# A change to a kernel

A Trainium2 kernel in raw Bass. Each change is traced through the code before it is run; then its result is given, and at the end why.

## The inputs

From the reference program:

~~~python
kernel_name = 'mk_hybrid_d1_jaxref_r8_df8f7e'
~~~

The reference program's inputs, by name, type and shape:

~~~text
L0_attn_a_hidden_state: float32 [4, 512, 128]
L0_attn_a_Wq: float32 [128, 32]
L0_attn_a_bq: float32 [32]
L0_attn_a_Wk: float32 [128, 32]
L0_attn_a_bk: float32 [32]
L0_attn_a_Wv: float32 [128, 32]
L0_attn_a_bv: float32 [32]
L0_attn_a_Wg: float32 [128, 32]
L0_attn_a_bg: float32 [32]
L0_attn_a_Wo: float32 [32, 128]
L0_attn_a_bo: float32 [128]
L0_attn_b_in_proj_w: float32 [128, 512]
L0_attn_b_conv_w: float32 [256, 4]
L0_attn_b_conv_b: float32 [256]
L0_attn_b_x_proj_w: float32 [256, 40]
L0_attn_b_dt_proj_w: float32 [8, 256]
L0_attn_b_dt_proj_b: float32 [256]
L0_attn_b_A_log: float32 [256, 16]
L0_attn_b_D_skip: float32 [256]
L0_attn_b_out_proj_w: float32 [256, 128]
L0_ffn_Wqkv: float32 [6, 128, 3072]
L0_ffn_q_scale: float32 [6, 64]
L0_ffn_k_scale: float32 [6, 64]
L0_ffn_Wo: float32 [6, 1024, 128]
L0_ffn_ln_g: float32 [6, 128]
L0_ffn_ln_b: float32 [6, 128]
L0_ffn_W1: float32 [6, 128, 682]
L0_ffn_b1: float32 [6, 682]
L0_ffn_W2: float32 [6, 341, 128]
L0_ffn_b2: float32 [6, 128]
~~~

## The kernel

This version passes the check below. Parts that the changes do not touch are left out, as marked.

~~~python
import numpy as np
import concourse.bass as bass
from concourse import mybir
from contextlib import ExitStack
F32 = mybir.dt.float32
F32R = mybir.dt.float32r
BF16 = mybir.dt.bfloat16
I32 = mybir.dt.int32
ALU = mybir.AluOpType
ACT = mybir.ActivationFunctionType
AX = mybir.AxisListType
P = 128
B, T, D = 4, 512, 128
EPS = 1e-5
DEPTH, HEADS, DH, WIN = 6, 16, 64, 32
INNER = HEADS * DH
HP = HEADS // 2
QK_SCALE = 8.0
DI = int(D * 4 * 2 / 3)
DT_TILES = [(0, 128), (128, 128), (256, DI - 256)]
TILES = T // P
WPT = P // WIN
CH = 512
NCH = 3 * INNER // CH
HC = CH // DH
QKC = 2 * INNER // CH
WQ = 3 * INNER // 4
PHASE = DEPTH * B
RSQ_K = 8.0 / 3.0
RSQ_C = (2.0 * RSQ_K ** 3) ** 2
MAGIC = 0x5F3759DF
MASKED = -1e30
NVEC = 9
GK = 32
RING = 4
NST, DIN, RANK, CONV = 16, 256, 8, 4
XPW = RANK + 2 * NST
SHIFT = 2 * (CONV - 1)
LOG1P = [float(c) for c in np.polynomial.chebyshev.Chebyshev.interpolate(
    lambda e: np.log1p(e) / e, 9, domain=[0, 1]).convert(kind=np.polynomial.Polynomial).coef]
def cnt(it, per_unit, j, k=0):
    return it * (TILES * per_unit) + (per_unit * j + k)
def wait(eng, sem, value):
    if isinstance(value, int) and value <= 0:
        return
    eng.wait_ge(sem, value)
def build(nc, a):
    ctx = ExitStack()
    with ctx:
        def sb(name, shape, dt=F32):
            return ctx.enter_context(nc.sbuf_tensor(name, shape, dt))
        def sem(name):
            return ctx.enter_context(nc.semaphore(name))
        xm = sb("x_main", [P, B, T])
        xf = sb("x_ffn", [P, B, T + 1])
# ... lines 56 to 62 left out
        CONSTS = ((ident, "ident"), (center, "center"), (mean, "mean"), (onehot, "onehot"), (maskrow, "maskrow"))
# ... lines 64 to 69 left out
        psum = ctx.enter_context(nc.psum_tensor("psum", [P, 8, CH], F32))
# ... lines 71 to 80 left out
        lnc_mm, lnx_ev, lnv_mm, lnstd_done, ln_rs, ln_diag_done, ln_spread = (
            sem(n) for n in ("lnc_mm", "lnx_ev", "lnv_mm", "lnstd_done", "ln_rs", "ln_diag_done", "ln_spread"))
# ... lines 83 to 88 left out
        def fsb(name, shape, dt=F32):
            return fctx.enter_context(nc.sbuf_tensor(name, shape, dt))
# ... lines 91 to 100 left out
            m["xh"] = fsb("xs_hi", [P, 2, P], F32R)
            m["xl"] = fsb("xs_lo", [P, 2, P], F32R)
# ... lines 103 to 191 left out
        S = {n: sem(n) for n in (
# ... lines 193 to 198 left out
        ln_done = [sem("ln0_done"), S["stream"], sem("ln2_done"), sem("ln3_done")]
# ... lines 200 to 203 left out
                nc.tensor.wait_ge(S["xs_lo"], cnt(it, 1, u, 1))
                nc.tensor.wait_ge(S["wconv"], layer * B + B)
# ... lines 206 to 215 left out
            nc.tensor.matmul(proj_ps[c % 2], xl, wh, start=False, stop=True).then_inc(S["qkv_mm"], 1)
        def pe_qk_t(it, u, after, groups):
            for g in groups:
                nc.tensor.wait_ge(S["rot_done"], cnt(it, QKC, u, g + 1))
                if g >= 2:
                    nc.tensor.wait_ge(S["qkT_ev"], cnt(it, 4, u, g - 1))
                elif after:
                    nc.tensor.wait_ge(S["pT_ev"], cnt(it, 2, u - 2, g + 1))
                for i in range(4):
                    last = nc.tensor.transpose(tr_ps[g % 2][:, i * P:(i + 1) * P],
                                               m["qk"][:, u % 2, (4 * g + i) * P:(4 * g + i + 1) * P],
                                               ident[:, :])
                last.then_inc(S["qkT_mm"], 1)
# ... lines 229 to 241 left out
        def pe_scores(it, u, half):
            t = u % TILES
            if half == 0:
                nc.tensor.wait_ge(S["qkT_ev"], cnt(it, 4, u, 4))
                for g in range(2):
                    wait(nc.tensor, S["exp1_done" if g else "sub_done"], cnt(it, 1, u))
                    nc.tensor.matmul(s_ps[g], onehot[64 * g:64 * g + 64, 1 if t == 0 else 0, :],
                                     maskrow[64 * g:64 * g + 64, :], start=True, stop=False,
# ... lines 250 to 261 left out
        def pe_pv(it, u, half):
            for hp in range(4 * half, 4 * half + 4, 2):
                for w in range(WPT):
                    for j in range(2):
                        for par in range(2):
# ... lines 267 to 272 left out
                            if half == 1 and hp == 6 and w == WPT - 1 and j == 1:
                                last.then_inc(S["o_mm"], 1)
        def pe_pv_ready(it, u, mlp):
            nc.tensor.wait_ge(vp_sem[u % 2], it * 512 + 256 * (u // 2 + 1))
            nc.tensor.wait_ge(S["pT_ev"], cnt(it, 2, u, 2))
            wait(nc.tensor, S["d1_ev"], cnt(it, 1, u))
            if mlp:
                pe_pv_banks(it - 1, u)
        def pe_pv_banks(e, u):
            if u == 0:
                nc.tensor.wait_ge(S["xc_ev"], 2 * (e + 1))
                nc.tensor.wait_ge(S["logv_done"], e + 1)
            elif u == 1:
                nc.tensor.wait_ge(S["h_done"], 2 * e + 1)
            elif u == 2:
                nc.tensor.wait_ge(S["hidden_done"], e + 1)
            else:
                nc.tensor.wait_ge(S["stream"], B + e + 1)
        def pe_wo(it, u):
            t = u % TILES
            if t == 0:
                nc.tensor.wait_ge(S["wo_in"], ((it + u // TILES) // B + 1) * 16)
            nc.tensor.wait_ge(S["oT_ev"], cnt(it, 2, u, 2))
            for hp in range(HP):
                last = nc.tensor.matmul(o_ps[0][:, 0:P], m["wo"][:, hp, :], m["ot"][:, hp, :],
                                        start=(hp == 0), stop=(hp == HP - 1))
            last.then_inc(S["d1_mm"], 1)
        def pe_center(e):
            nc.tensor.wait_ge(S["d1_ev"], cnt(e, 1, TILES))
            nc.tensor.matmul(o_ps[0], center[:, :], xf[:, e % B, 0:T], start=True, stop=True).then_inc(S["d2_mm"], 1)
        def pe_var(e):
            nc.tensor.wait_ge(S["xc_ev"], 2 * (e + 1))
            nc.tensor.matmul(o_ps[1], mean[:, :], ln_sq[:, :], start=True, stop=True).then_inc(S["d3_mm"], 1)
# ... lines 306 to 318 left out
        def pe_down(e, added_):
            nc.tensor.wait_ge(S["d1_ev"], added_)
            nc.tensor.wait_ge(S["w2_in"], (e // B + 1) * 32)
            nc.tensor.wait_ge(S["hidden_done"], e + 1)
            for j, (_, n) in enumerate(DT_TILES):
                last = nc.tensor.matmul(o_ps[0], m["w2"][:n, j, :], m["h"][:n, j, :], start=(j == 0), stop=(j == 2))
            last.then_inc(S["d5_mm"], 1)
        def pe_body(it, mlp, ahead):
            for u in range(TILES):
                added_ = cnt(it, 1, u)
# ... lines 329 to 388 left out
        def act_square(it, u, c):
            nc.scalar.wait_ge(S["qkv_mm"], cnt(it, NCH, u, c + 1))
            wait(nc.scalar, S["red_done"], cnt(it, QKC, u, c - 1))
            nc.scalar.activation(m["sq"][:, c % 2, :], proj_ps[c % 2], ACT.Square).then_inc(S["sq_done"], 1)
        def act_v(it, u, c):
            nc.scalar.wait_ge(S["qkv_mm"], cnt(it, NCH, u, QKC + c + 1))
            if c == 0:
                wait(nc.scalar, vp_sem[u % 2], it * 512 + 256 * (u // 2))
                wait(nc.scalar, vp_sem[(u + 1) % 2], it * 512 + 256 * ((u - 1) // 2 + 1))
            nc.scalar.activation(
                m["v"][:, u % 2, :, 256 * c:256 * c + 256].rearrange("p a (i e) -> p i a e", e=DH),
                proj_ps[c % 2].rearrange("p (i a e) -> p i a e", a=2, e=DH), ACT.Copy).then_inc(S["v_ev"], 1)
        def act_out_t(it, u):
            nc.scalar.wait_ge(S["o_mm"], cnt(it, 2, u, 2))
            wait(nc.scalar, S["d1_mm"], cnt(it, 1, u))
            for g in range(2):
                nc.scalar.activation(m["ot"][:, 4 * g:4 * g + 4, :], o_ps[g].rearrange("p (i q) -> p i q", i=4), ACT.Copy)\
                    .then_inc(S["oT_ev"], 1)
        def act_qk_t(it, u, groups):
            t = u % TILES
            wait(nc.scalar, S["s_mm"], cnt(it, 2, u))
            for g in groups:
                nc.scalar.wait_ge(S["qkT_mm"], cnt(it, 4, u, g + 1))
                hp = 4 * (g % 2)
                out = (m["qt"][:, hp:hp + 4, :] if g < 2
                       else m["kt"][:, hp:hp + 4, WIN + t * P:WIN + (t + 1) * P])
                nc.scalar.activation(out, tr_ps[g % 2].rearrange("p (i q) -> p i q", i=4), ACT.Copy)\
                    .then_inc(S["qkT_ev"], 1)
        def act_probs_t(it, u):
            for g in range(2):
                nc.scalar.wait_ge(S["pT_mm"], cnt(it, 2, u, g + 1))
                wait(nc.scalar, S["o_mm"], cnt(it, 2, u - 1, 2))
                nc.scalar.activation(m["pt"][:, 4 * g:4 * g + 4, :], tr_ps[g].rearrange("p (i q) -> p i q", i=4),
                                     ACT.Copy).then_inc(S["pT_ev"], 1)
        def act_exp_odd(it, u):
            nc.scalar.wait_ge(S["max_done"], cnt(it, 1, u, 1))
            wait(nc.scalar, S["pT_mm"], cnt(it, 2, u))
            wait(nc.scalar, S["den_done"], cnt(it, 1, u))
            for hp in range(HP):
                last = nc.scalar.activation(m["p"][:, hp, 1, :], s_ps[1][:, 2 * WIN * hp:2 * WIN * (hp + 1)], ACT.Exp,
                                            bias=m["mx"][:, 1, hp:hp + 1],
                                            accum_out=m["den"][:, 1, hp:hp + 1])
            last.then_inc(S["exp1_done"], 1)
        def act_exp_even(it, u):
            nc.scalar.wait_ge(S["sub_done"], cnt(it, 1, u, 1))
            nc.scalar.activation(m["p"][:, :, 0, :], m["p"][:, :, 0, :], ACT.Exp)\
                .then_inc(S["exp0_done"], 1)
        def act_center(e):
            nc.scalar.wait_ge(S["d2_mm"], e + 1)
            wait(nc.scalar, S["xn1"], e)
            nc.scalar.activation(ln_xc[:, :], o_ps[0], ACT.Copy).then_inc(S["xc_ev"], 1)
            wait(nc.scalar, S["d5_mm"], e)
            nc.scalar.activation(ln_sq[:, :], o_ps[0], ACT.Square).then_inc(S["xc_ev"], 1)
        def act_rstd(e):
            nc.scalar.wait_ge(S["d3_mm"], e + 1)
            wait(nc.scalar, S["hidden_done"], e)
            nc.scalar.activation(ln_rstd[:, :], o_ps[1], ACT.Ln, bias=eps_t[:, :]).then_inc(S["logv_done"], 1)
            nc.scalar.wait_ge(S["logv_done"], e + 1)
            nc.scalar.activation(ln_rstd[:, :], ln_rstd[:, :], ACT.Exp, scale=-0.5).then_inc(S["rstd_done"], 1)
        def act_gelu(e, j):
            n = DT_TILES[j][1]
            nc.scalar.wait_ge(S["d4_mm"], 3 * e + j + 1)
            if j == 0:
                nc.scalar.wait_ge(S["vec_in"], (e // B + 1) * 16)
            if j == 0:
                wait(nc.scalar, S["hidden_done"], e)
            if j == 2:
                nc.scalar.wait_ge(S["h_done"], 2 * e + 1)
            nc.scalar.activation(m["gl"][:n, j % 2, :], o_ps[1][:n, :], ACT.Gelu,
                                 bias=m["vec"][:n, 5 + j:6 + j]).then_inc(S["gelu_done"], 1)
        def act_body(it, mlp, ahead):
            for u in range(TILES):
                proj, nxt = ahead or u + 2 < TILES, ahead or u + 1 < TILES
                if nxt:
                    act_qk_t(it, u + 1, (0, 1))
                if proj:
                    act_square(it, u + 2, 2)
                if nxt:
                    act_qk_t(it, u + 1, (2, 3))
                if proj:
                    act_square(it, u + 2, 3)
                if mlp and u == 0:
                    act_center(it - 1)
                if mlp and u in (1, 2):
                    act_gelu(it - 1, u - 1)
                act_probs_t(it, u)
                if proj:
                    act_v(it, u + 2, 0)
                if mlp and u == 0:
                    act_rstd(it - 1)
                if mlp and u == 2:
                    act_gelu(it - 1, 2)
                if mlp and u in (1, 2):
                    nc.scalar.preload_act_table_set("natural_log_exp_and_others")
                if proj:
                    act_v(it, u + 2, 1)
                if ahead or u + 3 < TILES:
                    act_square(it, u + 3, 0)
                if nxt:
                    act_exp_odd(it, u + 1)
                    act_exp_even(it, u + 1)
                act_out_t(it, u)
                if ahead or u + 3 < TILES:
                    act_square(it, u + 3, 1)
        def act_ffn(first):
            last = first + PHASE - 1
            for u in range(2):
                for c in range(QKC):
                    act_square(first, u, c)
                for c in range(2):
                    act_v(first, u, c)
            act_qk_t(first, 0, range(4))
            nc.scalar.preload_act_table_set("natural_log_exp_and_others")
            act_exp_odd(first, 0)
            act_exp_even(first, 0)
            act_square(first, 2, 0)
            act_square(first, 2, 1)
            act_body(first, False, True)
            if first == 0:
                act_body(1, True, True)
            with nc.scalar.Fori(max(first + 1, 2), last) as it:
                act_body(it, True, True)
            act_body(last, True, False)
            act_center(last)
            act_rstd(last)
            for j in range(3):
                act_gelu(last, j)
        V = nc.vector
        def dve_xs(it, u):
            t, b = u % TILES, (it + u // TILES) % B
            wait(V, S["qkv_mm"], cnt(it, NCH, u - 1))
            V.wait_ge(S["stream"], it + u // TILES + 1)
            src = xf[:, b, t * P:(t + 1) * P]
            V.tensor_scalar(m["xh"][:, u % 2, :], src, 1.0, None, ALU.mult).then_inc(S["xs_hi"], 1)
            V.wait_ge(S["xs_hi"], cnt(it, 1, u, 1))
            V.tensor_tensor(m["xl"][:, u % 2, :], src, m["xh"][:, u % 2, :].bitcast(F32), ALU.subtract)\
                .then_inc(S["xs_lo"], 1)
        def dve_tables(layer, half):
            V.wait_ge(S["qks_in"], (layer + 1) * 16)
            tiles = slice(2 * half, 2 * half + 2)
            wait(V, S["m_done"], (layer * B - 1) * (TILES * QKC) + (2 * half + 2) * QKC)
            V.tensor_tensor(m["rots"][:, tiles, :], m["rot"][:, tiles, :],
                            m["qks"][:, :].unsqueeze(1).to_broadcast([P, 2, 4 * DH]), ALU.mult)\
                .then_inc(S["rots_done"], 1)
        def dve_rotate(layer, j, u, chunks):
            it, t = layer * B + j, u % TILES
            if t % 2 == 0 and chunks[0] == 0:
                V.wait_ge(S["rots_done"], 2 * layer + (2 * ((j + u // TILES) // B) + t // 2 + 1))
            for c in chunks:
                o = 2 * DH * (c // 2)
                ps = proj_ps[c % 2].rearrange("p (h e) -> p h e", e=DH).unsqueeze(1).to_broadcast([P, 2, HC, DH])
                cos_sin = m["rots"][:, t, o:o + 2 * DH].rearrange("p (a e) -> p a e", a=2).unsqueeze(2)\
                    .to_broadcast([P, 2, HC, DH])
                V.wait_ge(S["sq_done"], cnt(it, QKC, u, c + 1))
                wait(V, S["add_done"], cnt(it, QKC, u, c - 1))
                V.tensor_tensor(m["mm"][:, c % 2, :, :].rearrange("p a (h e) -> p a h e", e=DH), ps, cos_sin, ALU.mult)\
                    .then_inc(S["m_done"], 1)
                V.tensor_reduce(m["ss"][:, HC * c:HC * c + HC],
                                m["sq"][:, c % 2, :].rearrange("p (h e) -> p h e", e=DH), AX.X, ALU.add)\
                    .then_inc(S["red_done"], 1)
        SEED, STEPS = 6, 4
        def dve_rnorm(it, u):
            n = [0]
            def link(ins):
                n[0] += 1
                ins.then_inc(S["seed"], 1)
                if n[0] < SEED:
                    V.wait_ge(S["seed"], cnt(it, SEED, u, n[0]))
            ss, hs, y, t_ = m["ss"][:, :], m["hs"][:, :], m["ny"][:, :], m["nt"][:, :]
            V.wait_ge(S["red_done"], cnt(it, QKC, u, QKC))
            wait(V, S["newton"], cnt(it, STEPS, u))
            link(V.tensor_scalar(hs, ss, 1e-24, -RSQ_C, ALU.max, ALU.mult))
            link(V.tensor_scalar(y.bitcast(I32), hs.bitcast(I32), -0.5, float(MAGIC - 2 ** 30), ALU.mult, ALU.add))
            link(V.tensor_tensor(t_, y, y, ALU.mult))
            link(V.tensor_tensor(ss, t_, hs, ALU.mult))
            link(V.scalar_tensor_tensor(t_, ss, 10.0 / 3.0, ss, ALU.add, ALU.mult))
            link(V.scalar_tensor_tensor(y, t_, 5.0, y, ALU.add, ALU.mult))
        def dve_softmax_in(it, u):
            V.wait_ge(S["s_mm"], cnt(it, 2, u, 2))
            wait(V, S["exp1_done"], cnt(it, 1, u))
            V.tensor_reduce(m["mx"][:, :, :], psum[:, 4:6, :].rearrange("p g (h k) -> p g h k", k=2 * WIN), AX.X, ALU.max,
                            negate=True).then_inc(S["max_done"], 1)
            V.wait_ge(S["max_done"], cnt(it, 1, u, 1))
            wait(V, S["pT_mm"], cnt(it, 2, u))
            wait(V, S["den_sum"], cnt(it, 1, u))
            V.tensor_tensor(m["p"][:, :, 0, :], s_ps[0].rearrange("p (h k) -> p h k", k=2 * WIN),
                            m["mx"][:, 0, :].unsqueeze(2).to_broadcast([P, HP, 2 * WIN]), ALU.add)\
                .then_inc(S["sub_done"], 1)
        def dve_den(it, u):
            V.wait_ge(S["exp0_done"], cnt(it, 1, u, 1))
            wait(V, S["den_done"], cnt(it, 1, u))
            V.tensor_reduce(m["den"][:, 0, :], m["p"][:, :, 0, :], AX.X, ALU.add).then_inc(S["den_sum"], 1)
            V.wait_ge(S["den_sum"], cnt(it, 1, u, 1))
            V.wait_ge(S["exp1_done"], cnt(it, 1, u, 1))
            wait(V, S["pn_done"], cnt(it, 2, u - 1))
            V.reciprocal(m["rden"][:, u % 2, :, :], m["den"][:, :, :]).then_inc(S["den_done"], 1)
        def stream(b):
            return ((slice(0, 64), xf[0:64, b, 0:T]), (slice(64, 128), xf[64:128, b, 1:1 + T]))
        def dve_wo(it, u):
            b, at = (it + u // TILES) % B, u % TILES * P
            V.wait_ge(S["d1_mm"], cnt(it, 1, u, 1))
            low, high = xf[0:64, b, at:at + P], xf[64:128, b, 1 + at:1 + at + P]
            V.tensor_tensor(low, o_ps[0][0:64, 0:P], low, ALU.add)
            V.tensor_tensor(high, o_ps[0][64:128, 0:P], high, ALU.add).then_inc(S["d1_ev"], 1)
        def dve_norm(e):
            V.wait_ge(S["vec_in"], (e // B + 1) * 16)
            V.wait_ge(S["rstd_done"], e + 1)
            wait(V, S["d4_mm"], 3 * e)
            V.scalar_tensor_tensor(m["xn"][:, :], ln_xc[:, :], m["vec"][:, 0:1], ln_rstd[:, :], ALU.mult, ALU.mult)\
                .then_inc(S["xn1"], 1)
            V.wait_ge(S["xn1"], e + 1)
            V.tensor_scalar(m["xn"][:, :], m["xn"][:, :], m["vec"][:, 1:2], None, ALU.add).then_inc(S["xn2"], 1)
        def dve_hidden(e, j):
            n = DT_TILES[j][1]
            V.wait_ge(S["gelu_done"], 3 * e + j + 1)
            wait(V, S["d5_mm"], e)
            V.scalar_tensor_tensor(m["h"][:n, j, :], o_ps[0][:n, :], m["vec"][:n, 2 + j:3 + j], m["gl"][:n, j % 2, :],
                                   ALU.add, ALU.mult).then_inc(S["hidden_done" if j == 2 else "h_done"], 1)
        def dve_down(e):
            V.wait_ge(S["d5_mm"], e + 1)
            V.wait_ge(S["d1_ev"], cnt(e, 1, TILES))
            for rows, x in stream(e % B):
                last_ = V.scalar_tensor_tensor(x, o_ps[0][rows, :], m["vec"][rows, 8:9], x, ALU.add, ALU.add)
            last_.then_inc(S["stream"], 1)
        def dve_body(layer, j, mlp, ahead, more):
            it = layer * B + j
            for u in range(TILES):
                proj, nxt, prev = ahead or u + 2 < TILES, ahead or u + 1 < TILES, mlp or u > 0
                if proj:
                    dve_rotate(layer, j, u + 2, (0,))
                dve_den(it, u)
                if proj:
                    dve_rotate(layer, j, u + 2, (1,))
                if prev:
                    dve_wo(it, u - 1)
                if ahead or u + 3 < TILES:
                    dve_xs(it, u + 3)
                if proj:
                    dve_rotate(layer, j, u + 2, (2, 3))
                if mlp and u == 2:
                    dve_hidden(it - 1, 1)
                if proj:
                    dve_rnorm(it, u + 2)
                if mlp and u == 1:
                    dve_hidden(it - 1, 0)
                if mlp and u == 3:
                    dve_down(it - 1)
                if mlp and u == 2:
                    dve_hidden(it - 1, 2)
                if nxt:
                    dve_softmax_in(it, u + 1)
                if mlp and u == 0:
                    dve_norm(it - 1)
                if u == 0 and more:
                    dve_weights(it)
                if u == 0 and ahead and j == B - 1:
                    dve_tables(layer + 1, 0)
                if u == 2 and ahead and j == B - 1:
                    dve_tables(layer + 1, 1)
        def dve_weights(it):
            k = it + B
            par, at = (k // 4) % 2, (k % 4) * WQ
            V.wait_ge(S["wstaged"], (k + 1) * 16)
            hi = m["wh"][:, par, bass.ds(at, WQ)]
            V.tensor_scalar(hi, m["wst"][:, 0, :], 1.0, None, ALU.mult).then_inc(S["whi_done"], 1)
            V.wait_ge(S["whi_done"], k + 1)
            V.tensor_tensor(m["wl"][:, par, bass.ds(at, WQ)], m["wst"][:, 0, :], hi.bitcast(F32), ALU.subtract)\
                .then_inc(S["wconv"], 1)
        def dve_ffn(first):
            last, layer = first + PHASE - 1, first // B
            dve_tables(layer, 0)
            dve_tables(layer, 1)
            dve_xs(first, 0)
            dve_xs(first, 1)
            dve_rotate(layer, 0, 0, range(QKC))
            dve_rnorm(first, 0)
            dve_xs(first, 2)
            dve_rotate(layer, 0, 1, range(QKC))
            dve_rnorm(first, 1)
            dve_softmax_in(first, 0)
            for j in range(B):
                dve_body(layer, j, j > 0, True, True)
            with nc.vector.Fori(layer + 1, layer + DEPTH - 1) as l:
                for j in range(B):
                    dve_body(l, j, True, True, True)
            for j in range(B):
                dve_body(layer + DEPTH - 1, j, True, j < B - 1, j < B - 1 or first == 0)
            dve_wo(last, 3)
            dve_norm(last)
            for j in range(3):
                dve_hidden(last, j)
            dve_down(last)
        G = nc.gpsimd
        def pool_newton(it, u):
            n = [0]
            def link(ins):
                n[0] += 1
                ins.then_inc(S["newton"], 1)
                G.wait_ge(S["newton"], cnt(it, STEPS, u, n[0]))
            y, t_ = m["ny"][:, :], m["nt"][:, :]
            G.wait_ge(S["seed"], cnt(it, SEED, u, SEED))
            wait(G, S["rot_done"], cnt(it, QKC, u - 1))
            link(G.tensor_tensor(t_, y, y, ALU.mult))
            link(G.tensor_tensor(t_, t_, m["hs"][:, :], ALU.mult))
            link(G.tensor_tensor(t_, t_, rsq_3kk[:, :], ALU.add))
            link(G.tensor_tensor(m["rn"][:, u % 2, :], y, t_, ALU.mult))
        def pool_probs(it, u):
            G.wait_ge(S["den_done"], cnt(it, 1, u, 1))
            for par in range(2):
                p = m["p"][:, :, par, :]
                G.tensor_tensor(p, p, m["rden"][:, u % 2, par, :].unsqueeze(2).to_broadcast([P, HP, 2 * WIN]), ALU.mult).then_inc(S["pn_done"], 1)
        def pool_rotate(it, u, norm):
            qk = m["qk"][:, u % 2, :]
            wait(G, S["qkT_mm"], cnt(it, 4, u - 1))
            for c in range(QKC):
                G.wait_ge(S["m_done"], cnt(it, QKC, u, c + 1))
                half = "p (h a e) -> p h a e"
                cos = m["mm"][:, c % 2, 0, :].rearrange(half, a=2, e=DH // 2)
                sin = m["mm"][:, c % 2, 1, :].rearrange(half, a=2, e=DH // 2)
                G.tensor_tensor(qk[:, c * CH:(c + 1) * CH].rearrange(half, a=2, e=DH // 2), cos, sin[:, :, ::-1, :], ALU.add)\
                    .then_inc(S["add_done"], 1)
                if norm and c == 0:
                    pool_probs(it, u - 2)
            pool_newton(it, u)
            for c in range(QKC):
                G.wait_ge(S["add_done"], cnt(it, QKC, u, c + 1))
                part = qk[:, c * CH:(c + 1) * CH].rearrange("p (h e) -> p h e", e=DH)
                G.tensor_tensor(part, part, m["rn"][:, u % 2, HC * c:HC * c + HC].unsqueeze(2)
                                .to_broadcast([P, HC, DH]), ALU.mult).then_inc(S["rot_done"], 1)
        def pool_ffn(first):
            last = first + PHASE - 1
            G.wait_ge(zeroed, 3)
            for u in range(2):
                pool_rotate(first, u, False)
            with nc.gpsimd.Fori(first, last) as it:
                for u in range(TILES):
                    pool_rotate(it, u + 2, True)
            for u in range(TILES):
                if u + 2 < TILES:
                    pool_rotate(last, u + 2, True)
                else:
                    pool_probs(last, u)
        SP = nc.sync
        def sp_pairs(it, u):
            t = u % TILES
            SP.wait_ge(S["v_ev"], cnt(it, 2, u, 2))
            wait(SP, S["o_mm"], (it * TILES + (u - 1)) * 2)
            for par in range(2):
                for half in range(2):
                    for w in range(WPT):
                        slot, src_w = u % 2, w if half else w - 1
                        if src_w < 0:
                            slot, src_w = ((u - 1) % 2, WPT - 1) if t else (slot, 0)
                        at = 64 * par + 32 * half
                        SP.dma_start(m["vp"][at:at + WIN, u % 2, w, :],
                                     m["v"][WIN * src_w:WIN * src_w + WIN, slot, par, :])\
                            .then_inc(vp_sem[u % 2], 16)
        def sp_weights(k):
            wait(SP, S["wconv"], k)
            SP.dma_start(m["wst"][:, 0, :], a["Wqkv"][(k // 4) % DEPTH, :, bass.ds((k % 4) * WQ, WQ)])\
                .then_inc(S["wstaged"], 16)
        def sp_scales(layer):
            wait(SP, S["rots_done"], 2 * layer)
            SP.dma_start(m["qks"][:, :], a["qk_scale"][layer % DEPTH, :, :].to_broadcast([P, 4 * DH]))\
                .then_inc(S["qks_in"], 16)
        def sp_wo(layer):
            wait(SP, S["d1_mm"], layer * B * TILES)
            SP.dma_start(m["wo"][:, :, :], a["Wo"][layer % DEPTH, :, :].rearrange("(h p) n -> p h n", p=P))\
                .then_inc(S["wo_in"], 16)
        def sp_w1(layer):
            wait(SP, S["d4_mm"], 3 * B * layer)
            SP.dma_start(m["w1"][:, :], a["W1"][layer % DEPTH, :, :]).then_inc(S["w1_in"], 16)
        def sp_w2(layer):
            l = layer % DEPTH
            wait(SP, S["d5_mm"], layer * B)
            SP.dma_start(m["w2"][:, 0:2, :], a["W2"][l, 0:2 * P, :].rearrange("(j p) n -> p j n", p=P))\
                .then_inc(S["w2_in"], 16)
            SP.dma_start(m["w2"][0:DI - 2 * P, 2, :], a["W2"][l, 2 * P:DI, :]).then_inc(S["w2_in"], 16)
            SP.wait_ge(S["stream"], B + layer * B)
            SP.dma_start(m["vec"][:, :], a["vectors"][l, :, :]).then_inc(S["vec_in"], 16)
        def sp_ffn(first):
# ... lines 770 to 774 left out
            for u in range(2):
                sp_pairs(first, u)
            def body(layer, j, fetch, ahead, more, scales):
                it = layer * B + j
                for u in range(TILES):
# ... lines 780 to 814 left out
        def act_ln(stage):
            n = stage * B
            for b in range(B):
                nc.scalar.wait_ge(lnc_mm, n + b + 1)
                if stage % 2:
                    for rows, x in stream(b):
                        last = nc.scalar.activation(x, psum[rows, b, :], ACT.Copy)
                    last.then_inc(lnx_ev, 1)
                else:
                    nc.scalar.activation(xf[:, b, 1:1 + T], psum[:, b, :], ACT.Copy).then_inc(lnx_ev, 1)
                if b >= 3:
                    nc.scalar.wait_ge(lnv_mm, n + b - 2)
                nc.scalar.activation(hidden[:, b % 3, :], psum[:, b, :], ACT.Square).then_inc(lnx_ev, 1)
            for b in range(B):
                nc.scalar.wait_ge(lnv_mm, n + b + 1)
                nc.scalar.activation(ln_cols[:, 0, b, :], psum[:, B + b, 0:TILES], ACT.Sqrt, bias=eps_t[:, :])\
                    .then_inc(lnstd_done, 1)
        def dve_ln(stage):
            n = stage * B
            def scale(b):
                V.wait_ge(ln_spread, n + b + 1)
                if stage % 2:
                    for rows, x in stream(b):
                        last = V.tensor_tensor(x, x, psum[rows, B + b, :], ALU.mult)
                    last.then_inc(ln_done[stage], 1)
                else:
                    V.tensor_tensor(xf[:, b, 1:1 + T], xf[:, b, 1:1 + T], psum[:, B + b, :], ALU.mult)\
                        .then_inc(ln_done[stage], 1)
            for b in range(B):
                V.wait_ge(lnstd_done, n + b + 1)
# ... lines 845 to 854 left out
        def dve_add(stage):
            V.wait_ge(S["stream"], B + PHASE * stage)
            for b in range(B):
                for rows, x in stream(b):
                    last = V.tensor_tensor(xm[rows, b, :], xm[rows, b, :], x, ALU.add)
                last.then_inc(x_ready, 1)
        GLA_IN = (("w", "gla_w"), ("b", "gla_b"), ("wo", "gla_wo"), ("bo", "gla_bo"), ("pick", "gla_pick"))
        def sp_gla(sp):
            for dst, name in GLA_IN:
                sp.dma_start(gb[dst][:], a[name]).then_inc(gs["in"], 16)
        def pe_gla():
            nc.tensor.wait_ge(gs["in"], 16 * len(GLA_IN))
            nc.tensor.wait_ge(ln_done[0], B)
            banks = [proj_ps[0], proj_ps[1], tr_ps[0], tr_ps[1]]
            for j in range(4):
# ... lines 870 to 876 left out
            def gather(v, r):
                nc.tensor.wait_ge(gs["sq"], v + 1)
                nc.tensor.wait_ge(gs["gather_sel"], v + 1)
                nc.tensor.matmul(s_ps[0], gb["gather"][:, r, :], gb["sq"][:, r, :], start=False, stop=False)\
                    .then_inc(gs["sum_mm"], 1)
            def spread(v, r, first=False):
                nc.tensor.wait_ge(gs["spread_sel"], v + 1)
                if not first:
                    nc.tensor.wait_ge(gs["kv"], v - 1)
                nc.tensor.matmul(proj_ps[r % 2], gb["spread"][:, r, :, :].rearrange("p b k -> p (b k)"), gb["v"][:, :],
                                 start=True, stop=True).then_inc(gs["vb_mm"], 1)
# ... lines 888 to 893 left out
            for v in range(GK - RING, GK):
                if v + 2 < GK:
                    spread(v + 2, (v + 2) % RING)
                gather(v, v % RING)
            nc.tensor.matmul(s_ps[0], gb["zero"][:, :], gb["v"][:, :], start=False, stop=True).then_inc(gs["sum_mm"], 1)
            nc.tensor.wait_ge(gs["o_ev"], 1)
            for b in range(B):
# ... lines 901 to 904 left out
        def act_gla():
            nc.scalar.wait_ge(gs["in"], 16 * len(GLA_IN))
            banks = [proj_ps[0], proj_ps[1], tr_ps[0], tr_ps[1]]
            for j, (dst, func) in enumerate((("q", ACT.Identity), ("k", ACT.Sigmoid), ("g", ACT.Sigmoid),
                                             ("v", ACT.Identity))):
                nc.scalar.wait_ge(gs["proj_mm"], j + 1)
                nc.scalar.activation(gb[dst][:, :], banks[j], func, bias=gb["b"][:, j:j + 1]).then_inc(gs["proj_ev"], 1)
            def select(v, r, first=False):
                if not first:
                    nc.scalar.wait_ge(gs["vb_mm"], v - (RING - 1))
                nc.scalar.activation(gb["spread"][:, r, :, :],
                                     ident[:, :].rearrange("p (b v) -> p b v", v=GK)[:, :, bass.ds(v, 1)]
                                     .to_broadcast([P, B, GK]), ACT.Copy).then_inc(gs["spread_sel"], 1)
                if not first:
                    nc.scalar.wait_ge(gs["sum_mm"], v - (RING - 1))
                nc.scalar.activation(gb["gather"][:, r, :], gb["pick"][:, bass.ds(4 * (GK - 1) - 4 * v, P)], ACT.Copy)\
                    .then_inc(gs["gather_sel"], 1)
# ... lines 922 to 927 left out
            nc.scalar.wait_ge(gs["sum_mm"], GK + 1)
            nc.scalar.activation(gb["o"][:, :], s_ps[0], ACT.Copy).then_inc(gs["o_ev"], 1)
        def dve_gla():
            V.memset(gb["zero"][:, :], 0.0).then_inc(gs["zero"], 1)
            V.wait_ge(gs["proj_ev"], 4)
            def one(v, r, first=False):
                V.wait_ge(gs["vb_mm"], v + 1)
                if not first:
                    V.wait_ge(gs["st"], v - (RING - 1))
                V.tensor_tensor(gb["kv"][:, r, :], proj_ps[r % 2], gb["k"][:, :], ALU.mult).then_inc(gs["kv"], 1)
                V.wait_ge(gs["kv"], v + 1)
                if not first:
                    V.wait_ge(gs["sq"], v - (RING - 1))
                V.tensor_tensor_scan(gb["st"][:, r, :], gb["g"][:, :], gb["kv"][:, r, :], 0.0, ALU.mult, ALU.add)\
                    .then_inc(gs["st"], 1)
# ... lines 943 to 951 left out
        def pool_gla():
            G.wait_ge(gs["proj_ev"], 4)
            def one(v, r, first=False):
                G.wait_ge(gs["st"], v + 1)
                if not first:
                    G.wait_ge(gs["sum_mm"], v - (RING - 1))
                G.tensor_tensor(gb["sq"][:, r, :], gb["st"][:, r, :], gb["q"][:, :], ALU.mult).then_inc(gs["sq"], 1)
            for r in range(RING):
                one(r, r, True)
            with nc.gpsimd.Fori(1, GK // RING) as i:
                for r in range(RING):
                    one(RING * i + r, r)
        MB_IN = (("win", "mb_in_w"), ("conv", "mb_conv"), ("cols", "mb_cols"), ("xw", "mb_x_w"), ("dtw", "mb_dt_w"),
                 ("alog", "mb_alog"), ("wout", "mb_out_w"), ("part", "mb_part"), ("bc", "mb_bc_pick"))
        def sp_mamba(sp):
            sp.wait_ge(x_ready, 3 * B)
            for dst, name in MB_IN:
                sp.dma_start(mb[dst][:], a[name]).then_inc(ms["in"], 16)
        def pe_mamba():
            T_ = nc.tensor
# ... lines 972 to 995 left out
                def spread(n):
                    if n >= 2:
                        T_.wait_ge(ms["bu"], 32 * b + 2 * (n - 1))
                        T_.wait_ge(ms["c_ev"], 16 * b + (n - 1))
                    T_.matmul(psum[:, n % 2, :], mb["bc"][:, n, :], mb["parts"][:, :], start=True, stop=True)\
                        .then_inc(ms["b_mm"], 1)
                    T_.matmul(psum[:, 2 + n % 2, :], mb["bc"][:, NST + n, :], mb["parts"][:, :], start=True, stop=True)\
                        .then_inc(ms["c_mm"], 1)
# ... lines 1004 to 1023 left out
        def act_mamba():
            A_ = nc.scalar
            A_.wait_ge(ms["in"], len(MB_IN) * 16)
            A_.activation(mb["a"][:, :, :], mb["alog"][:, :, :], ACT.Exp).then_inc(ms["a1"], 1)
            def batch(b, first):
                A_.wait_ge(ms["in_mm"], 4 * b + 2)
                if not first:
                    A_.wait_ge(ms["conv"], 8 * b)
                A_.activation(mb["xp"][:, :, SHIFT:], psum[:, 0:2, :], ACT.Copy).then_inc(ms["x_ev"], 1)
                A_.wait_ge(ms["in_mm"], 4 * b + 4)
                if not first:
                    A_.wait_ge(ms["yo"], 4 * b)
                A_.activation(mb["zs"][:, :, :], psum[:, 2:4, :], ACT.Silu).then_inc(ms["z_ev"], 1)
                A_.wait_ge(ms["conv"], 8 * b + 8)
                for j in range(2):
                    last = A_.activation(mb["u"][:, j, :], mb["cv"][:, j, :], ACT.Silu, bias=mb["cols"][:, j, 0:1])
                last.then_inc(ms["u_ev"], 1)
                A_.wait_ge(ms["xd_mm"], b + 1)
                if not first:
                    A_.wait_ge(ms["dt_mm"], b)
                    A_.wait_ge(ms["split"], 6 * b)
                A_.activation(mb["xd"][:, :], psum[0:3 * XPW, 6, :], ACT.Copy).then_inc(ms["xd_ev"], 1)
                A_.wait_ge(ms["dt_ev"], b + 1)
                A_.activation(mb["ab"][:, :, :], mb["y"][:, :, :], ACT.Abs).then_inc(ms["abs"], 1)
                A_.wait_ge(ms["abs"], b + 1)
                A_.activation(mb["e"][:, :, :], mb["ab"][:, :, :], ACT.Exp, scale=-1.0).then_inc(ms["exp"], 1)
                A_.wait_ge(ms["poly"], (len(LOG1P) + 2) * b + (len(LOG1P) + 2))
                A_.wait_ge(ms["a2"], 1)
                for n in range(NST):
                    for j in range(2):
                        if not (first and n < 2):
                            A_.wait_ge(ms["h"], 32 * b + 2 * n + j - 3)
                        A_.activation(mb["da"][:, n % 2, j, :], mb["dl"][:, j, :], ACT.Exp, scale=mb["a"][:, j, n:n + 1])\
                            .then_inc(ms["da"], 1)
                    A_.wait_ge(ms["c_mm"], 16 * b + n + 1)
                    if not (first and n < 2):
                        A_.wait_ge(ms["hc"], 32 * b + 2 * (n - 1))
                    A_.activation(mb["c"][:, n % 2, :], psum[:, 2 + n % 2, :], ACT.Copy).then_inc(ms["c_ev"], 1)
            batch(0, True)
            with A_.Fori(1, B) as b:
                batch(b, False)
        def dve_mamba():
            V.wait_ge(ms["in"], len(MB_IN) * 16)
            V.memset(mb["xp"][:, :, 0:SHIFT], 0.0).then_inc(ms["zero"], 1)
            V.wait_ge(ms["a1"], 1)
            V.tensor_scalar(mb["a"][:, :, :], mb["a"][:, :, :], -1.0, None, ALU.mult).then_inc(ms["a2"], 1)
            V.wait_ge(ms["zero"], 1)
            NP_ = len(LOG1P) + 2
            def batch(b, first):
# ... lines 1073 to 1075 left out
                for k in range(CONV):
                    for j in range(2):
                        src, tap = mb["xp"][:, j, k:k + T], mb["conv"][:, j, k:k + 1]
                        if k == 0:
                            V.tensor_scalar(mb["cv"][:, j, :], src, tap, None, ALU.mult).then_inc(ms["conv"], 1)
                        else:
                            V.wait_ge(ms["conv"], 8 * b + (2 * (k - 1) + j + 1))
# ... lines 1083 to 1094 left out
                V.wait_ge(ms["split"], 6 * b + 1)
                V.tensor_tensor(mb["r1"][:, :], mb["xd"][:, :], mb["hi"][:, :], ALU.subtract).then_inc(ms["split"], 1)
                V.wait_ge(ms["split"], 6 * b + 2)
                V.tensor_copy(mb["mid"][:, :], mb["r1"][:, :]).then_inc(ms["split"], 1)
                V.tensor_scalar(mb["pa"][:, :], mb["hi"][:, :], part[:, 0:1], None, ALU.mult)
                V.wait_ge(ms["split"], 6 * b + 3)
                V.tensor_tensor(mb["r2"][:, :], mb["r1"][:, :], mb["mid"][:, :], ALU.subtract).then_inc(ms["split"], 1)
                V.wait_ge(ms["split"], 6 * b + 4)
                V.scalar_tensor_tensor(mb["pb"][:, :], mb["mid"][:, :], part[:, 1:2], mb["pa"][:, :], ALU.mult, ALU.add)\
# ... lines 1104 to 1110 left out
                e, pl = mb["e"][:, :, :], mb["pl"][:, :, :]
                V.tensor_scalar(pl, e, LOG1P[-1], None, ALU.mult).then_inc(ms["poly"], 1)
                for i, c in enumerate(LOG1P[-2::-1]):
                    V.wait_ge(ms["poly"], NP_ * b + (i + 1))
# ... lines 1115 to 1155 left out
            def batch(b, first):
                for n in range(NST):
                    G.wait_ge(ms["c_ev"], 16 * b + n + 1)
                    for j in range(2):
                        k = 2 * n + j
                        G.wait_ge(ms["h"], 32 * b + k + 1)
                        if not (first and n < 2):
                            G.wait_ge(ms["y_mm"], 32 * b + k - 3)
                        G.tensor_tensor(mb["hc"][:, n % 2, j, :], mb["h"][:, n % 2, j, :], mb["c"][:, n % 2, :], ALU.mult)\
                            .then_inc(ms["hc"], 1)
# ... lines 1166 to 1216 left out
        def _(act):
            act.wait_ge(zeroed, 3)
            act_ln(0)
            act_gla()
            act_ln(1)
            act_ffn(0)
            act_ln(2)
            act_mamba()
            act_ln(3)
            act_ffn(PHASE)
            for g in range(B):
                act.wait_ge(out_tr, g + 1)
                nc.scalar.activation(xrows[:, 4 * g:4 * g + 4, :], tr_ps[g % 2].rearrange("p (i c) -> p i c", i=4),
                                     ACT.Copy).then_inc(out_ev, 1)
        def dve_ffn_start(n, stage):
            V.memset(m["kt"][:, :, 0:WIN], 0.0).then_inc(zeroed, 1)
            V.wait_ge(rot_in, 16 * n)
            V.wait_ge(ln_done[stage], B)
            V.wait_ge(zeroed, 3 + n)
        @block.vector
        def _(dve):
            V.memset(xf[:, :, 0:1], 0.0).then_inc(zeroed, 1)
            V.memset(eps_t[:, :], EPS).then_inc(zeroed, 1)
            V.memset(rsq_3kk[:, :], 3.0 * RSQ_K ** 2).then_inc(zeroed, 1)
# ... lines 1241 to 1260 left out
        def _(pool):
            pool_gla()
            pool_ffn(0)
            pool_mamba()
            pool_ffn(PHASE)
def constants():
# ... lines 1267 to 1276 left out
    def two(x, y):
        return np.concatenate([x, y], -1)
# ... lines 1279 to 1288 left out
    onehot[:WIN] = np.tile(np.eye(WIN), (1, WPT))[:, None, :]
# ... lines 1290 to 1299 left out
    return {"gla_pick": pick, "mb_part": part, "mb_bc_pick": bc.astype(bf), "rot": np.ascontiguousarray(rot), "maskrow": np.tile(maskrow.reshape(64, CH), (2, 1)).astype(bf),
            "onehot": np.tile(onehot, (2, 1, 1)).astype(bf), "ident": np.eye(P, dtype=np.float32),
            "center": (np.eye(P) - 1.0 / P).astype(np.float32), "mean": np.full((P, P), 1.0 / P, np.float32)}
def layout(inputs):
# ... lines 1304 to 1313 left out
    for j, (at, n) in enumerate(DT_TILES):
# ... lines 1315 to 1318 left out
    def chan(x):
        return x.reshape(2, P, -1).transpose(1, 0, 2)
    g = {n: f["L0_attn_a_" + n] for n in ("Wq", "bq", "Wk", "bk", "Wv", "bv", "Wg", "bg", "Wo", "bo")}
    r["gla_w"] = np.stack([g["Wq"], g["Wk"], g["Wg"], g["Wv"]], 1)
    r["gla_b"] = np.tile(np.stack([g["bq"], g["bk"], g["bg"], g["bv"]], 1), (B, 1))
# ... lines 1324 to 1338 left out
def kernel(**inputs):
# ... lines 1340 to 1345 left out
    tensors = {name[3:]: nc.dram_tensor(name, value.shape, mybir.dt.from_np(value.dtype), kind="ExternalInput").ap()
               for name, value in arrays.items()}
    tensors["out"] = nc.dram_tensor("out_x", (B, T, D), F32, kind="ExternalOutput").ap()
# ... lines 1349 to 1352 left out
~~~

## The check

Each version is built for the chip and then run in the instruction-level simulator with its race detector on. The run must end, and the outputs must be finite and agree with the reference within bounds. A version can fail by a data race, a semaphore race, a deadlock, NaN or inf, wrong values, a read of memory that it has not written, or a refusal by the build. The simulator fills memory that was never written with NaN and refuses most reads of bytes that still belong to an earlier tile. The race detector takes semaphore waits and drains, with what follows from them, as order. Queue order serves between TensorE's matmuls and transposes, except in the row-tile case below; on another engine it does not order a compute instruction's write after an earlier compute instruction's read, whatever the distance. It also counts as data races, when nothing orders them, two engines on one PSUM bank and 32-partition quadrant, reads included; two matmuls from different row tiles of one tiling mode into one bank and quadrant; and two Pool instructions in which different Q7 cores both read or both write the same 16 partitions, the cores being counted from each operand's start partition. A wait on an engine's compute instruction covers its earlier compute instructions. Most reads of SBUF or PSUM bytes last written under another tensor's name are refused, padding included.

## Change 1, to the kernel above

~~~diff
--- before.py
+++ after.py
@@ -456,9 +456,22 @@
                 nc.scalar.wait_ge(S["h_done"], 2 * e + 1)
             nc.scalar.activation(m["gl"][:n, j % 2, :], o_ps[1][:n, :], ACT.Gelu,
                                  bias=m["vec"][:n, 5 + j:6 + j]).then_inc(S["gelu_done"], 1)
-        def act_body(it, mlp, ahead):
+        def act_xs(it, u):
+            t, b = u % TILES, (it + u // TILES) % B
+            wait(nc.scalar, S["qkv_mm"], cnt(it, NCH, u - 1))
+            nc.scalar.wait_ge(S["stream"], it + u // TILES + 1)
+            nc.scalar.activation(m["xh"][:, u % 2, :], xf[:, b, t * P:(t + 1) * P], ACT.Copy).then_inc(S["xs_hi"], 1)
+        def act_weights(it):
+            k = it + B
+            nc.scalar.wait_ge(S["wstaged"], (k + 1) * 16)
+            nc.scalar.activation(m["wh"][:, (k // 4) % 2, bass.ds((k % 4) * WQ, WQ)], m["wst"][:, 0, :], ACT.Copy)\
+                .then_inc(S["whi_done"], 1)
+        def act_body(layer, j, mlp, ahead, more):
+            it = layer * B + j
             for u in range(TILES):
                 proj, nxt = ahead or u + 2 < TILES, ahead or u + 1 < TILES
+                if ahead or u + 3 < TILES:
+                    act_xs(it, u + 3)
                 if nxt:
                     act_qk_t(it, u + 1, (0, 1))
                 if proj:
@@ -476,6 +489,8 @@
                     act_v(it, u + 2, 0)
                 if mlp and u == 0:
                     act_rstd(it - 1)
+                if u == 0 and more:
+                    act_weights(it)
                 if mlp and u == 2:
                     act_gelu(it - 1, 2)
                 if mlp and u in (1, 2):
@@ -492,37 +507,34 @@
                     act_square(it, u + 3, 1)
         def act_ffn(first):
             last = first + PHASE - 1
+            act_xs(first, 0)
+            act_xs(first, 1)
             for u in range(2):
                 for c in range(QKC):
                     act_square(first, u, c)
                 for c in range(2):
                     act_v(first, u, c)
+                if u == 0:
+                    act_xs(first, 2)
             act_qk_t(first, 0, range(4))
             nc.scalar.preload_act_table_set("natural_log_exp_and_others")
             act_exp_odd(first, 0)
             act_exp_even(first, 0)
             act_square(first, 2, 0)
             act_square(first, 2, 1)
-            act_body(first, False, True)
-            if first == 0:
-                act_body(1, True, True)
-            with nc.scalar.Fori(max(first + 1, 2), last) as it:
-                act_body(it, True, True)
-            act_body(last, True, False)
+            layer = first // B
+            for j in range(B):
+                act_body(layer, j, j > 0, True, True)
+            with nc.scalar.Fori(layer + 1, layer + DEPTH - 1) as l:
+                for j in range(B):
+                    act_body(l, j, True, True, True)
+            for j in range(B):
+                act_body(layer + DEPTH - 1, j, True, j < B - 1, j < B - 1 or first == 0)
             act_center(last)
             act_rstd(last)
             for j in range(3):
                 act_gelu(last, j)
         V = nc.vector
-        def dve_xs(it, u):
-            t, b = u % TILES, (it + u // TILES) % B
-            wait(V, S["qkv_mm"], cnt(it, NCH, u - 1))
-            V.wait_ge(S["stream"], it + u // TILES + 1)
-            src = xf[:, b, t * P:(t + 1) * P]
-            V.tensor_scalar(m["xh"][:, u % 2, :], src, 1.0, None, ALU.mult).then_inc(S["xs_hi"], 1)
-            V.wait_ge(S["xs_hi"], cnt(it, 1, u, 1))
-            V.tensor_tensor(m["xl"][:, u % 2, :], src, m["xh"][:, u % 2, :].bitcast(F32), ALU.subtract)\
-                .then_inc(S["xs_lo"], 1)
         def dve_tables(layer, half):
             V.wait_ge(S["qks_in"], (layer + 1) * 16)
             tiles = slice(2 * half, 2 * half + 2)
@@ -610,7 +622,7 @@
             for rows, x in stream(e % B):
                 last_ = V.scalar_tensor_tensor(x, o_ps[0][rows, :], m["vec"][rows, 8:9], x, ALU.add, ALU.add)
             last_.then_inc(S["stream"], 1)
-        def dve_body(layer, j, mlp, ahead, more):
+        def dve_body(layer, j, mlp, ahead):
             it = layer * B + j
             for u in range(TILES):
                 proj, nxt, prev = ahead or u + 2 < TILES, ahead or u + 1 < TILES, mlp or u > 0
@@ -621,26 +633,22 @@
                     dve_rotate(layer, j, u + 2, (1,))
                 if prev:
                     dve_wo(it, u - 1)
-                if ahead or u + 3 < TILES:
-                    dve_xs(it, u + 3)
                 if proj:
                     dve_rotate(layer, j, u + 2, (2, 3))
+                if mlp and u == 1:
+                    dve_hidden(it - 1, 0)
                 if mlp and u == 2:
                     dve_hidden(it - 1, 1)
+                if mlp and u == 3:
+                    dve_down(it - 1)
                 if proj:
                     dve_rnorm(it, u + 2)
-                if mlp and u == 1:
-                    dve_hidden(it - 1, 0)
-                if mlp and u == 3:
-                    dve_down(it - 1)
                 if mlp and u == 2:
                     dve_hidden(it - 1, 2)
                 if nxt:
                     dve_softmax_in(it, u + 1)
                 if mlp and u == 0:
                     dve_norm(it - 1)
-                if u == 0 and more:
-                    dve_weights(it)
                 if u == 0 and ahead and j == B - 1:
                     dve_tables(layer + 1, 0)
                 if u == 2 and ahead and j == B - 1:
@@ -658,21 +666,18 @@
             last, layer = first + PHASE - 1, first // B
             dve_tables(layer, 0)
             dve_tables(layer, 1)
-            dve_xs(first, 0)
-            dve_xs(first, 1)
             dve_rotate(layer, 0, 0, range(QKC))
             dve_rnorm(first, 0)
-            dve_xs(first, 2)
             dve_rotate(layer, 0, 1, range(QKC))
             dve_rnorm(first, 1)
             dve_softmax_in(first, 0)
             for j in range(B):
-                dve_body(layer, j, j > 0, True, True)
+                dve_body(layer, j, j > 0, True)
             with nc.vector.Fori(layer + 1, layer + DEPTH - 1) as l:
                 for j in range(B):
-                    dve_body(l, j, True, True, True)
+                    dve_body(l, j, True, True)
             for j in range(B):
-                dve_body(layer + DEPTH - 1, j, True, j < B - 1, j < B - 1 or first == 0)
+                dve_body(layer + DEPTH - 1, j, True, j < B - 1)
             dve_wo(last, 3)
             dve_norm(last)
             for j in range(3):
@@ -697,7 +702,18 @@
             for par in range(2):
                 p = m["p"][:, :, par, :]
                 G.tensor_tensor(p, p, m["rden"][:, u % 2, par, :].unsqueeze(2).to_broadcast([P, HP, 2 * WIN]), ALU.mult).then_inc(S["pn_done"], 1)
-        def pool_rotate(it, u, norm):
+        def pool_xs(it, u):
+            t, b = u % TILES, (it + u // TILES) % B
+            G.wait_ge(S["xs_hi"], cnt(it, 1, u, 1))
+            G.tensor_tensor(m["xl"][:, u % 2, :], xf[:, b, t * P:(t + 1) * P], m["xh"][:, u % 2, :].bitcast(F32),
+                            ALU.subtract).then_inc(S["xs_lo"], 1)
+        def pool_weights(it):
+            k = it + B
+            at = bass.ds((k % 4) * WQ, WQ)
+            G.wait_ge(S["whi_done"], k + 1)
+            G.tensor_tensor(m["wl"][:, (k // 4) % 2, at], m["wst"][:, 0, :], m["wh"][:, (k // 4) % 2, at].bitcast(F32),
+                            ALU.subtract).then_inc(S["wconv"], 1)
+        def pool_rotate(it, u, norm, xs):
             qk = m["qk"][:, u % 2, :]
             wait(G, S["qkT_mm"], cnt(it, 4, u - 1))
             for c in range(QKC):
@@ -709,25 +725,38 @@
                     .then_inc(S["add_done"], 1)
                 if norm and c == 0:
                     pool_probs(it, u - 2)
+                if xs and c == 1:
+                    pool_xs(it, u + 1)
             pool_newton(it, u)
             for c in range(QKC):
                 G.wait_ge(S["add_done"], cnt(it, QKC, u, c + 1))
                 part = qk[:, c * CH:(c + 1) * CH].rearrange("p (h e) -> p h e", e=DH)
                 G.tensor_tensor(part, part, m["rn"][:, u % 2, HC * c:HC * c + HC].unsqueeze(2)
                                 .to_broadcast([P, HC, DH]), ALU.mult).then_inc(S["rot_done"], 1)
+        def pool_body(layer, j, ahead, more):
+            it = layer * B + j
+            for u in range(TILES):
+                if ahead or u + 2 < TILES:
+                    pool_rotate(it, u + 2, True, ahead or u + 3 < TILES)
+                else:
+                    pool_probs(it, u)
+                if u == 0 and more:
+                    pool_weights(it)
         def pool_ffn(first):
-            last = first + PHASE - 1
+            layer = first // B
             G.wait_ge(zeroed, 3)
-            for u in range(2):
-                pool_rotate(first, u, False)
-            with nc.gpsimd.Fori(first, last) as it:
-                for u in range(TILES):
-                    pool_rotate(it, u + 2, True)
-            for u in range(TILES):
-                if u + 2 < TILES:
-                    pool_rotate(last, u + 2, True)
-                else:
-                    pool_probs(last, u)
+            pool_xs(first, 0)
+            pool_xs(first, 1)
+            pool_rotate(first, 0, False, False)
+            pool_xs(first, 2)
+            pool_rotate(first, 1, False, False)
+            for j in range(B):
+                pool_body(layer, j, True, True)
+            with nc.gpsimd.Fori(layer + 1, layer + DEPTH - 1) as l:
+                for j in range(B):
+                    pool_body(l, j, True, True)
+            for j in range(B):
+                pool_body(layer + DEPTH - 1, j, j < B - 1, j < B - 1 or first == 0)
         SP = nc.sync
         def sp_pairs(it, u):
             t = u % TILES
@@ -1223,6 +1252,7 @@
             act_ln(2)
             act_mamba()
             act_ln(3)
+            act.wait_ge(ln_done[3], B)
             act_ffn(PHASE)
             for g in range(B):
                 act.wait_ge(out_tr, g + 1)
~~~

### Trace

1. The diff, in order.
 - `act_xs` and `act_weights` are new on ScalarE. They write `xh` and `wh`, wait on `qkv_mm`, `stream` and `wstaged`, and increment `xs_hi` and `whi_done`.
 - `act_body` takes `(layer, j, mlp, ahead, more)`. It starts with `act_xs(it, u + 3)` and calls `act_weights` at u=0.
 - `act_ffn` gains three prologue `act_xs` calls and loops by layer.
 - `dve_xs` is removed, as is the `dve_weights` call in the body. `dve_hidden(…, 0)` and `dve_down` move ahead of `dve_rnorm`.
 - `pool_xs` and `pool_weights` are new on GpSimd. They write `xl` and `wl` and increment `xs_lo` and `wconv`. `pool_body` loops by layer.
 - The ACT block gains `act.wait_ge(ln_done[3], B)`.

2. Trip counts. On all three engines the first layer gives 4 bodies, `Fori(layer + 1, layer + DEPTH - 1)` gives 4 trips of 4, and the last layer gives 4, so 24 = PHASE. `mlp` is false only at the first body, and `ahead` only at the last. Units of xs: ScalarE does 0, 1, 2, then u+3 per body; the last body does only u=0 (unit 3). Pool does 0, 1, 2, then `pool_xs(it, u + 1)` inside `pool_rotate(it, u + 2, …)`, which is u+3 under the same condition. The counts agree.

3. Is `xh` overwritten while something still reads it? Unit u+3 shares its slot with u+1. `act_xs(it, u+3)` waits `qkv_mm` at `cnt(it, NCH, u+2)`, so projections of units through u+1 are complete. Those matmuls followed PE's wait `S["xs_lo"], cnt(it, 1, u, 1)`, so Pool's read of the old `xh` is also behind it. `pool_xs` waits on `xs_hi`, after ScalarE's `qkv_mm` wait, so `xl` inherits the order.

4. Is `xf` read after the right write? At it=0, u=1, unit 4 has b=1 and waits `stream` ≥ 2; LN stage 1 gives 4. At it=9, u=1 the wait is 11, and `dve_down(6)` brings 4+7=11; e=6 has b=2, and (9+1)%4=2. In the second FFN the wait begins at 25 while `stream` is already 28, so it orders nothing for LN 3; the new `ln_done[3]` wait does that. Pool's read follows through `xs_hi`.

5. Can a later `dve_wo` overwrite `xf` under the moved reads? The high half writes columns `1 + at` to `at + P`, so tile t touches the first column of tile t+1. `dve_wo(it, t)` needs `d1_mm`, which needs `oT_ev` of t. `act_out_t(it, t)` comes after `act_exp_odd(it, t+1)`, which waits `max_done`, hence `s_mm`, `qkT_ev`, `rot_done` and `qkv_mm` of t+1, hence `xs_lo` of t+1. Both reads of the shared column are ordered before the write.

6. Weights. The remaining definition of `dve_weights` can still serve k=0..3, though its early callers are in left-out lines. At it=0, k=4: ScalarE waits `wstaged` ≥ 80, writes `wh` parity 1 and brings `whi_done` to 5; Pool waits 5 and brings `wconv` to 5. Do two engines race on these semaphores? `sp_weights(4)` waits `wconv` ≥ 4 before staging, so DVE's increments precede ScalarE's and Pool's. `wst` is refilled only after Pool's `wconv`, and Pool had waited for ScalarE. For the overwritten parity, `act_v(it, 2, 0)` just before has waited `qkv_mm` of the current layer, so the preceding layer's projections are complete. Pool inherits that through `whi_done`.

7. Could Pool's new wait hang? `pool_xs(u+3)` sits after add c=1 and needs the first instruction of ScalarE body u. The end of ScalarE body u-1 needs `o_mm` of u-1, which needs `d1_ev` through u-2 and one of `h_done`, `hidden_done` or `stream`, all produced in DVE body u-1. DVE's rotate c=3 waits for `add_done` of c=1 at most, which is before `pool_xs`. No cycle follows from the printed lines. In the prologue, `pool_xs(first, 2)` waits for `act_xs(first, 2)` after `act_v(0)`; PE projection 0 needs only `xs_lo` 1, already given.

8. Could the moved `dve_hidden`/`dve_down` hang? `dve_hidden(it-1, 0)` at u=1 needs `gelu_done`; ScalarE reaches `act_gelu` after squares 2 and 3 of u+2, whose `red_done` needs are c=0 and c=1, issued earlier by DVE. `dve_rnorm(u+2)` feeds transposes of the next body. PE's printed pieces before up or down need `d1_ev` and rotations already issued. `pe_body` is partly left out, so its exact order is not claimed.

9. A narrower question: `act_weights` stands before `act_v(it, 2, 1)`, while `sp_pairs` waits `v_ev` of both halves. If the staging DMA for k=it+4 stood behind `sp_pairs(it, 2)` on SP, ScalarE and SP would wait on each other. That body of `sp_ffn` is left out, so this cannot be decided; it remains the chief risk.

10. Start of the first FFN. PE's first projection used to follow DVE's wait for `ln_done[1]` ≥ B; now `xs_lo` = 1 follows `stream` ≥ 1. Does a bank conflict arise? By then ScalarE has read LN banks 0-3, since its last four waits on `lnv_mm` follow all squares. DVE's remaining `scale(b)` reads `psum[:, B + b]`, banks 5 to 7. `s_ps` is 4 and 5 by `psum[:, 4:6, :]`, and scores come after DVE rotations, hence after `dve_ffn_start`. The declaration of `proj_ps` is left out; projections also wait `wconv` ≥ 4. Nothing printed shows an overlap.

11. Operands. ScalarE and GpSimd touch only SBUF here, on all 128 partitions, so each Q7 core stays on its own 16. The Trainium skill, in "GPSIMD Engine Reference", states that a Pool instruction reading another core's partitions needs a wait; every new Pool read stays on its own partitions. `xh` is read through `.bitcast(F32)` as before. `F32R` output on these engines is not excluded by the Trainium skill, which does not say how it rounds. `xl` takes the remainder of the stored `xh`, so the pair still sums to x up to rounding.

12. Removed waits. `dve_xs` waited on `qkv_mm`, `stream` and `xs_hi`; DVE's other accesses have `sq_done`, `d1_mm`, `seed` and `newton`. `rnorm` keeps its chain, and `ss` is rewritten after `seed` waits covering its reads. `kt`'s memset still reaches PE through `m_done` and `rot_done`.

13. Weighing. No race or wrong count was found. The riskiest new access is Pool's and ScalarE's read of `xf` in the second FFN, closed by `act.wait_ge(ln_done[3], B)`. The open possibility is the SP order of step 9, a hang. A pass is forecast.

Verdict before the run: it passes the check (chance of passing: 73 in 100).

### Result

The version passed the check. It also gave the right result on a Trainium2 chip.

## Why change 1 passed

A near version failed with a data race:

~~~text
RaceCondition: Single-core race (core 0)
WRITE(x_ffn) without proper synchronization with prior op READ(x_ffn) which is Pool instruction #1630, but this WRITE is only synchronized with Pool instructions through #1629.
Prior Instruction I-26530 :  PL TensorTensor wait:S[xs_hi]>=97 out=[dt.float32r@xs_lo_set:[[256, 128], [1, 128]]] in=[dt.float32@x_ffn_set:[[2052, 128], [1, 128]], dt.float32@xs_hi_set:[[256, 128], [1, 128]]] op=AluOpType.subtract  update:S[xs_lo]++1
[cut]
~~~

From that version to this one:

~~~diff
--- before.py
+++ after.py
@@ -1253,4 +1253,5 @@
             act_mamba()
             act_ln(3)
+            act.wait_ge(ln_done[3], B)
             act_ffn(PHASE)
             for g in range(B):
~~~

It could most easily have broken at the start of the second FFN. `act_xs` waits for `S["stream"], it + u // TILES + 1`, which at it=24, u=0 is 25. By then `stream` already stands at 28: 4 from the stage 1 layer norm, which uses it as `ln_done[1]`, and 24 from `dve_down`. So that wait orders nothing against layer norm 3, which scales `xf` on VectorE and counts in `ln_done[3]`.

Before the change VectorE made both parts itself, after `V.wait_ge(ln_done[stage], B)` in `dve_ffn_start`. With the reads moved, `act.wait_ge(ln_done[3], B)` does that work: ScalarE passes it only after four scaled batches, and Pool follows through `xs_hi`.

The near version lacks only this line. Its message names a Pool read of `x_ffn` behind `xs_hi` >= 97, which is cnt(24, 1, 0, 1) = 24·4+1, so `pool_xs(24, 0)`. The unordered write is not named; likely it is the `V.tensor_tensor(x, x, psum[rows, B + b, :], ALU.mult)` of `dve_ln(3)`.

The rule comes from the check's statement and the message: a read and a write of the same bytes on two engines need a semaphore order. The counts come from the code.

The trace in hindsight. The forecast was right, and steps 4 and 13 decided it: the wait of 25 against 28 recounts correctly, and the near version's race is the one that the named line prevents.

Step 7 is false in one place. It says `o_mm` of u-1 needs "one of `h_done`, `hidden_done` or `stream`, all produced in DVE body u-1". For u-1 = 0, `pe_pv_banks` waits instead on `xc_ev` and `logv_done`, which ScalarE increments in `act_center` and `act_rstd` earlier in that same body. The conclusion of no cycle stands. Step 1 has a slip: the loop by layer is in `pool_ffn`; `pool_body` itself loops over the tiles of one batch.

Step 9 rested on the left-out `sp_ffn`; the pass settles that hang. Steps 8 and 10 rested in part on left-out `pe_body` and `proj_ps`; the pass shows no hang or bank race there.

To carry over. When reads of a buffer move to another engine, check at every re-entry whether the semaphore that they wait on still counts the latest writer, since a total left from an earlier phase passes at once. The order that the old engine's wait gave at the phase's start must then be given to the new engine too, for instance by its own wait, as on ScalarE here, or through a semaphore that follows such a wait, as on Pool through `xs_hi`.
